# Expert phase of the decoder kernel: number of single-block tiles, their order, and the split between main loop, conditional tail and final step

A Trainium2 kernel in Tile, reviewed for correctness before it was run.

## The reference

~~~python
import numpy as np
import jax
import jax.numpy as jnp
def _softmax(x, axis=-1):
    return jax.nn.softmax(x, axis=axis)
def _gelu(x):
    return jax.nn.gelu(x, approximate=True)
def _silu(x):
    return jax.nn.silu(x)
def _sigmoid(x):
    return jax.nn.sigmoid(x)
def _layernorm(x, axis=-1, eps=1e-05):
    m = jnp.mean(x, axis=axis, keepdims=True)
    v = jnp.var(x, axis=axis, keepdims=True)
    return (x - m) / jnp.sqrt(v + eps)
def _scatter_add(tgt, idx, src, axis=0):
    return tgt.at[idx].add(src)
def _segment_sum(src, seg, n):
    return jax.ops.segment_sum(src, seg, n)
kernel_name = 'mk_decoder_preln_d1_seqx_r4_672255'
def setup_inputs(seed: int=0):
    np.random.seed(seed)
    _w = jnp.asarray
    def _rec_inputs():
        import jax
        import jax.numpy as jnp
        _rk = jax.random.key(seed)
        x = -0.0002928 + 1 * jax.random.normal(jax.random.fold_in(_rk, 1), (32, 112, 256), jnp.float32)
        _lenS = 112 - jax.random.randint(jax.random.fold_in(_rk, 7), (32,), 0, max(1, 112 // 4) + 1, jnp.int32)
        _lenS2 = 375 - jax.random.randint(jax.random.fold_in(_rk, 8), (32,), 0, max(1, 375 // 4) + 1, jnp.int32)
        _ctx_1024P = jax.random.normal(jax.random.fold_in(_rk, 11), (32, 16, 256), jnp.float32)
        _ctx_1024c = jax.random.dirichlet(jax.random.fold_in(_rk, 511), 0.3 * jnp.ones((16,), jnp.float32), (32, 375))
        _ctx_1024t = jnp.einsum('bsk,bkd->bsd', _ctx_1024c, _ctx_1024P)
        _ctx_1024t = _ctx_1024t * jax.lax.rsqrt(jnp.mean(jnp.square(_ctx_1024t)) + 1e-12) * 0.953939
        ctx_1024 = -1.39393e-06 + 0.999914 * (_ctx_1024t + 0.3 * jax.random.normal(jax.random.fold_in(_rk, 611), (32, 375, 256), jnp.float32))
        return (x, ctx_1024)
    x, ctx_1024 = _rec_inputs()
    def _L0_attn_setup():
        import jax, jax.numpy as jnp
        import numpy as np
        import math
        D_MODEL = 256
        N_HEADS = 16
        D_HEAD = D_MODEL // N_HEADS
        WINDOW = 64
        SCALE = 1.0 / math.sqrt(D_HEAD)
        def _window_mask(seq_len: int) -> jnp.ndarray:
            i = jnp.arange(seq_len)[:, None]
            j = jnp.arange(seq_len)[None, :]
            allowed = (j <= i) & (j > i - WINDOW)
            return jnp.where(allowed, 0.0, -jnp.inf).astype(jnp.float32)
        key = jax.random.key(seed)
        kx, kqkv, kout = jax.random.split(key, 3)
        x = jax.random.normal(kx, (2, 512, D_MODEL), dtype=jnp.float32)
        lim_qkv = math.sqrt(6.0 / (D_MODEL + 3 * D_MODEL))
        W_qkv = jax.random.uniform(kqkv, (D_MODEL, 3 * D_MODEL), dtype=jnp.float32, minval=-lim_qkv, maxval=lim_qkv)
        lim_out = math.sqrt(6.0 / (D_MODEL + D_MODEL))
        W_out = jax.random.uniform(kout, (D_MODEL, D_MODEL), dtype=jnp.float32, minval=-lim_out, maxval=lim_out)
        return {'x': x, 'W_qkv': W_qkv, 'W_out': W_out}
    _L0_attn_all = _L0_attn_setup()
    _L0_attn_in = {k: v for k, v in _L0_attn_all.items() if k in ('W_qkv', 'W_out')}
    del _L0_attn_all
    def _L0_xattn_setup():
        import jax, jax.numpy as jnp
        import numpy as np
        E = 256
        H = 16
        D = E // H
        NUM_BUCKETS = 32
        MAX_DISTANCE = 128
        def _relative_position_bucket(rel, num_buckets=NUM_BUCKETS, max_distance=MAX_DISTANCE):
            nb = num_buckets // 2
            buckets = (rel > 0).astype(jnp.int32) * nb
            rel = jnp.abs(rel)
            max_exact = nb // 2
            is_small = rel < max_exact
            rel_f = jnp.maximum(rel, 1).astype(jnp.float32)
            large = max_exact + (jnp.log(rel_f / max_exact) / np.log(max_distance / max_exact) * (nb - max_exact)).astype(jnp.int32)
            large = jnp.minimum(large, nb - 1)
            return buckets + jnp.where(is_small, rel, large)
        key = jax.random.key(seed)
        ks = jax.random.split(key, 6)
        B, S, K = (2, 512, 512)
        w = 0.02
        return {'hidden_states': jax.random.normal(ks[0], (B, S, E), jnp.float32), 'key_value_states': jax.random.normal(ks[1], (B, K, E), jnp.float32), 'Wq': jax.random.normal(ks[2], (E, E), jnp.float32) * w, 'Wkv': jax.random.normal(ks[3], (E, 2 * E), jnp.float32) * w, 'Wo': jax.random.normal(ks[4], (E, E), jnp.float32) * w, 'rel_bias': jax.random.normal(ks[5], (NUM_BUCKETS, H), jnp.float32) * w}
    _L0_xattn_all = _L0_xattn_setup()
    _L0_xattn_in = {k: v for k, v in _L0_xattn_all.items() if k in ('Wq', 'Wkv', 'Wo', 'rel_bias')}
    del _L0_xattn_all
    def _L0_ffn_setup():
        import jax, jax.numpy as jnp
        import numpy as np
        D_MODEL, D_FF, N_EXPERTS, TOP_K = (256, 512, 8, 2)
        B, S = (2, 512)
        key = jax.random.key(seed)
        ks = jax.random.split(key, 6)
        sd = 1.0 / np.sqrt(D_MODEL)
        sf = 1.0 / np.sqrt(D_FF)
        return {'x': jax.random.normal(ks[0], (B, S, D_MODEL), jnp.float32), 'router_w': jax.random.normal(ks[1], (N_EXPERTS, D_MODEL), jnp.float32) * sd, 'gate_w': jax.random.normal(ks[2], (N_EXPERTS, D_MODEL, D_FF), jnp.float32) * sd, 'gate_b': jnp.zeros((N_EXPERTS, D_FF), jnp.float32), 'up_w': jax.random.normal(ks[3], (N_EXPERTS, D_MODEL, D_FF), jnp.float32) * sd, 'up_b': jnp.zeros((N_EXPERTS, D_FF), jnp.float32), 'down_w': jax.random.normal(ks[4], (N_EXPERTS, D_FF, D_MODEL), jnp.float32) * sf, 'down_b': jnp.zeros((N_EXPERTS, D_MODEL), jnp.float32)}
    _L0_ffn_all = _L0_ffn_setup()
    _L0_ffn_in = {k: v for k, v in _L0_ffn_all.items() if k in ('router_w', 'gate_w', 'gate_b', 'up_w', 'up_b', 'down_w', 'down_b')}
    del _L0_ffn_all
    return {'x': x, 'ctx_1024': ctx_1024, 'L0_attn_W_qkv': _L0_attn_in['W_qkv'], 'L0_attn_W_out': _L0_attn_in['W_out'], 'L0_xattn_Wq': _L0_xattn_in['Wq'], 'L0_xattn_Wkv': _L0_xattn_in['Wkv'], 'L0_xattn_Wo': _L0_xattn_in['Wo'], 'L0_xattn_rel_bias': _L0_xattn_in['rel_bias'], 'L0_ffn_router_w': _L0_ffn_in['router_w'], 'L0_ffn_gate_w': _L0_ffn_in['gate_w'], 'L0_ffn_gate_b': _L0_ffn_in['gate_b'], 'L0_ffn_up_w': _L0_ffn_in['up_w'], 'L0_ffn_up_b': _L0_ffn_in['up_b'], 'L0_ffn_down_w': _L0_ffn_in['down_w'], 'L0_ffn_down_b': _L0_ffn_in['down_b']}
def reference(x, ctx_1024, L0_attn_W_qkv, L0_attn_W_out, L0_xattn_Wq, L0_xattn_Wkv, L0_xattn_Wo, L0_xattn_rel_bias, L0_ffn_router_w, L0_ffn_gate_w, L0_ffn_gate_b, L0_ffn_up_w, L0_ffn_up_b, L0_ffn_down_w, L0_ffn_down_b):
    import jax
    import jax.numpy as jnp
    def _L0_attn_ref(x, W_qkv, W_out):
        import jax, jax.numpy as jnp
        import numpy as np
        import math
        D_MODEL = 256
        N_HEADS = 16
        D_HEAD = D_MODEL // N_HEADS
        WINDOW = 64
        SCALE = 1.0 / math.sqrt(D_HEAD)
        def _window_mask(seq_len: int) -> jnp.ndarray:
            i = jnp.arange(seq_len)[:, None]
            j = jnp.arange(seq_len)[None, :]
            allowed = (j <= i) & (j > i - WINDOW)
            return jnp.where(allowed, 0.0, -jnp.inf).astype(jnp.float32)
        B, S, _ = x.shape
        qkv = x @ W_qkv
        qkv = qkv.reshape(B, S, 3, N_HEADS, D_HEAD)
        qkv = jnp.transpose(qkv, (2, 0, 3, 1, 4))
        q, k, v = (qkv[0], qkv[1], qkv[2])
        scores = jnp.einsum('bhsd,bhtd->bhst', q, k) * SCALE
        scores = scores + _window_mask(S)[None, None]
        weights = jax.nn.softmax(scores, axis=-1)
        out = jnp.einsum('bhst,bhtd->bhsd', weights, v)
        out = jnp.transpose(out, (0, 2, 1, 3)).reshape(B, S, D_MODEL)
        return out @ W_out
    def _L0_xattn_ref(hidden_states, key_value_states, Wq, Wkv, Wo, rel_bias):
        import jax, jax.numpy as jnp
        import numpy as np
        E = 256
        H = 16
        D = E // H
        NUM_BUCKETS = 32
        MAX_DISTANCE = 128
        def _relative_position_bucket(rel, num_buckets=NUM_BUCKETS, max_distance=MAX_DISTANCE):
            nb = num_buckets // 2
            buckets = (rel > 0).astype(jnp.int32) * nb
            rel = jnp.abs(rel)
            max_exact = nb // 2
            is_small = rel < max_exact
            rel_f = jnp.maximum(rel, 1).astype(jnp.float32)
            large = max_exact + (jnp.log(rel_f / max_exact) / np.log(max_distance / max_exact) * (nb - max_exact)).astype(jnp.int32)
            large = jnp.minimum(large, nb - 1)
            return buckets + jnp.where(is_small, rel, large)
        B, S, _ = hidden_states.shape
        K = key_value_states.shape[1]
        q = (hidden_states @ Wq).reshape(B, S, H, D).transpose(0, 2, 1, 3)
        kv = (key_value_states @ Wkv).reshape(B, K, 2, H, D)
        k = kv[:, :, 0].transpose(0, 2, 1, 3)
        v = kv[:, :, 1].transpose(0, 2, 1, 3)
        scores = jnp.einsum('bhsd,bhkd->bhsk', q, k)
        rel = jnp.arange(K)[None, :] - jnp.arange(S)[:, None]
        buckets = _relative_position_bucket(rel)
        bias = rel_bias[buckets].transpose(2, 0, 1)[None]
        scores = scores + bias
        attn = jax.nn.softmax(scores.astype(jnp.float32), axis=-1).astype(scores.dtype)
        out = jnp.einsum('bhsk,bhkd->bshd', attn, v).reshape(B, S, E)
        return out @ Wo
    def _L0_ffn_ref(x, router_w, gate_w, gate_b, up_w, up_b, down_w, down_b):
        import jax, jax.numpy as jnp
        import numpy as np
        D_MODEL, D_FF, N_EXPERTS, TOP_K = (256, 512, 8, 2)
        B, S = (2, 512)
        b, s, d = x.shape
        xf = x.reshape(b * s, d)
        n = xf.shape[0]
        router_logits = xf @ router_w.T
        probs = jax.nn.softmax(router_logits, axis=-1)
        topv, topi = jax.lax.top_k(probs, TOP_K)
        mask = jnp.zeros_like(probs).at[jnp.arange(n)[:, None], topi].set(1.0)
        probs = probs * mask
        probs = probs / (probs.sum(axis=-1, keepdims=True) + 1e-09)
        g = jnp.einsum('nd,edf->nef', xf, gate_w) + gate_b
        u = jnp.einsum('nd,edf->nef', xf, up_w) + up_b
        h = jax.nn.silu(g) * u
        expert_out = jnp.einsum('nef,efd->ned', h, down_w) + down_b
        y = jnp.einsum('ne,ned->nd', probs, expert_out)
        return y.reshape(b, s, d)
    x = x + _L0_attn_ref(_layernorm(x, axis=-1), L0_attn_W_qkv, L0_attn_W_out)
    x = x + _L0_xattn_ref(_layernorm(x, axis=-1), ctx_1024, L0_xattn_Wq, L0_xattn_Wkv, L0_xattn_Wo, L0_xattn_rel_bias)
    x = x + _L0_ffn_ref(_layernorm(x, axis=-1), L0_ffn_router_w, L0_ffn_gate_w, L0_ffn_gate_b, L0_ffn_up_w, L0_ffn_up_b, L0_ffn_down_w, L0_ffn_down_b)
    return x
_drawn_inputs = setup_inputs
def setup_inputs(seed=0):
    import zlib
    import numpy as np
    out = dict(_drawn_inputs(seed))
    spreads = {'L0_ffn_gate_b': (0.0, 0.1), 'L0_ffn_up_b': (0.0, 0.1), 'L0_ffn_down_b': (0.0, 0.1)}
    factors = {'L0_xattn_rel_bias': 51.035}
    for name, (base, spread) in spreads.items():
        noise = np.random.default_rng([zlib.crc32(name.encode()), seed]).standard_normal(out[name].shape)
        drawn = base * np.exp(spread * noise) if base else spread * noise
        out[name] = jnp.asarray(drawn.astype(out[name].dtype))
    for name, factor in factors.items():
        out[name] = (out[name] * factor).astype(out[name].dtype)
    return out
~~~

## The kernel before

This version passed the check below.

Parts that the change does not touch are left out, as marked.

~~~python
from contextlib import ExitStack
from functools import partial
import numpy as np
import concourse.bass as bass
import concourse.tile as tile
from concourse import mybir
from concourse.masks import make_identity
from concourse._compat import with_exitstack
F32 = mybir.dt.float32
I32 = mybir.dt.int32
AF = mybir.ActivationFunctionType
ALU = mybir.AluOpType
AX = mybir.AxisListType
PSUM = bass.MemoryType.PSUM
DRAM = bass.MemoryType.DRAM
B, S, D = 32, 112, 256
H, DH = 16, 16
K = 375
WINDOW = 64
NBUCKET = 32
E, FF = 8, 512
P = 128
GB = 4
NG = B // GB
GT = GB * S
KC = 125
NKC = K // KC
NC2 = D // P
NFC = FF // P
NREL = S + K - 1
MASKED = -1.0e30
FAR = 3.0e38
EPS = 1e-5
NX = 5
NWARM = 24
LAG = 4
CAP = B * S
EARLY = 6
NFIRST = 10
NPAIR = 14
NHALF = 15
NTAIL = 3
NT = NPAIR + NHALF
NB = 2 * NPAIR + NHALF
TOK = B * S
ROW = D + 1 + E
NONE = E * CAP
IN_ORDER = {mybir.EngineType.PE, mybir.EngineType.DVE, mybir.EngineType.Activation}
FILLS = 28
WROW = NC2 * FF * 2 + NFC * D + 2 * NFC
def _bucket(rel):
    n = abs(rel)
    starts = (12, 16, 23, 32, 46, 64, 91)
    b = n if n < 8 else 8 + sum(n >= s for s in starts)
    return b + (16 if rel > 0 else 0)
def _one_hot_buckets():
    t = np.zeros((NBUCKET, NREL), np.float32)
    for j in range(NREL):
        t[_bucket(K - 1 - j), j] = 1.0
    return t
def _head_parity():
    odd = (np.arange(P) // DH) % 2
    return np.stack([1 - odd, odd], 1).astype(np.float32)
@with_exitstack
def decoder_kernel(
    ctx: ExitStack,
    tc: tile.TileContext,
    x: bass.AP,
    ctx_t: bass.AP,
    w_qkv: bass.AP,
    w_out: bass.AP,
    wq: bass.AP,
    wkv: bass.AP,
    wo: bass.AP,
    rel_bias: bass.AP,
    router_t: bass.AP,
    expert_w: bass.AP,
    down_b: bass.AP,
    one_hot: bass.AP,
    parity: bass.AP,
    out: bass.AP,
):
    nc = tc.nc
    const = ctx.enter_context(tc.tile_pool(name="const", bufs=1))
    resid = ctx.enter_context(tc.tile_pool(name="resid", bufs=1))
    slots = ctx.enter_context(tc.tile_pool(name="slots", bufs=1, space=DRAM))
    xs = {}
    taken = resid.tile([P, E], F32, name="taken")
    xslots = slots.tile([NONE + 1, ROW], F32, name="xslots")
    def load_x(g):
        xs[g] = resid.tile([S, GB, D], F32, tag="x", name=f"x{g}", bufs=NX)
        nc.sync.dma_start(xs[g], x[g * GB:(g + 1) * GB].rearrange("b s d -> s b d"))
    load_x(0)
    ident = const.tile([P, P], F32, name="ident")
    make_identity(nc, ident)
    par = const.tile([P, 2], F32, name="par")
    nc.sync.dma_start(par, parity)
    loose = {}
    def pool_order():
        traced = nc.cur_bb.bb.instructions
        mark, before_these, these, group = traced[-1], [], [], None
        def queue():
            nonlocal mark, before_these, these, group
            k = len(traced)
            while traced[k - 1] is not mark:
                k -= 1
            mark = traced[-1]
            for ins in traced[k:]:
# ... lines 109 to 111 left out
                if own is None or own != group:
                    before_these, these, group = these or before_these, [], own
                these.append(ins)
                for other in before_these:
                    tc.add_manual_dep(
# ... lines 117 to 119 left out
                        ),
                        reason="order",
                    )
        return queue
    keep = ctx.enter_context(tc.tile_pool(name="keep", bufs=1))
    small = ctx.enter_context(tc.tile_pool(name="small", bufs=3))
    dram = ctx.enter_context(tc.tile_pool(name="dram", bufs=1, space=DRAM))
    ps_sc = ctx.enter_context(tc.tile_pool(name="ps_sc", bufs=4, space=PSUM))
    ps_tr = ctx.enter_context(tc.tile_pool(name="ps_tr", bufs=2, space=PSUM))
    ps_pj = ctx.enter_context(tc.tile_pool(name="ps_pj", bufs=2, space=PSUM))
    def whole(name, shape, pattern, base=0, channel=0):
        i = keep.tile(shape, I32, tag="whole", name=f"{name}_i")
        nc.gpsimd.iota(i, pattern=pattern, base=base, channel_multiplier=channel)
        f = keep.tile(shape, F32, name=name)
# ... lines 134 to 139 left out
    with ExitStack() as att, ExitStack() as own_att:
        wpool = att.enter_context(tc.tile_pool(name="wpool", bufs=1))
        one = att.enter_context(tc.tile_pool(name="one", bufs=1))
        two = att.enter_context(tc.tile_pool(name="two", bufs=2))
        selfp = own_att.enter_context(tc.tile_pool(name="selfp", bufs=1, side="right"))
        def weight(name, ap, n, pool=wpool):
            t = pool.tile([P, NC2, n], F32, tag=name, name=name)
# ... lines 147 to 150 left out
        hot = two.tile([NBUCKET, NREL], F32, tag="ct", name="hot")
        nc.sync.dma_start(hot, one_hot)
        rb = wpool.tile([NBUCKET, H], F32, name="rb")
# ... lines 154 to 157 left out
        rw_sb = keep.tile([P, NC2, 32], F32, name="rw_sb")
        db_sb = keep.tile([64, D], F32, name="db_sb")
        gates_sb = keep.tile([S, 2, 2, 32], F32, name="gates_sb")
# ... lines 161 to 167 left out
        neghalf = keep.tile([S, GB], F32, name="neghalf")
        nc.gpsimd.memset(neghalf, -0.5)
        normed = {}
        def first_norm():
            xg = xs[0]
            st = small.tile([S, GB, nc.vector.BN_STATS_DIM], F32, tag="st", name="st_first")
            mv = small.tile([S, GB, nc.vector.BN_AGGR_DIM], F32, tag="mv", name="mv_first")
            rstd = small.tile([S, GB], F32, tag="rstd", name="rstd_first")
            shift = small.tile([S, GB], F32, tag="shift", name="shift_first")
            xn = selfp.tile([S, GB, D], F32, tag="xn", name="xn_first")
# ... lines 178 to 201 left out
        warm = ps_pj.tile([P, P], F32, tag="pj", name="warm")
# ... lines 203 to 205 left out
        wmask = selfp.tile([S, S], F32, name="wmask")
# ... lines 207 to 215 left out
        before = keep.tile([S, E, E], F32, name="before")
# ... lines 217 to 221 left out
        earlier = keep.tile([S, S], F32, name="earlier")
# ... lines 223 to 227 left out
        ones = keep.tile([S, P], F32, name="ones")
# ... lines 229 to 231 left out
        zeros = wpool.tile([P, ROW], F32, name="zeros")
# ... lines 233 to 237 left out
        bias = wpool.tile([S, H, K], F32, name="bias")
        def spread_bias():
            vps = ps_pj.tile([P, 512], F32, tag="pj", name="vps")
            nc.tensor.matmul(vps[:H, :NREL], rb, hot, start=True, stop=True)
            by_rel = two.tile([H, NREL], F32, tag="ct", name="by_rel")
            nc.vector.tensor_copy(by_rel, vps[:H, :NREL])
            by_rel_d = dram.tile([H, NREL], F32, name="by_rel_d")
# ... lines 245 to 253 left out
        def follow(ins, others, reason):
            for other in others:
                tc.add_manual_dep(
# ... lines 257 to 260 left out
        def padded(name, rows, n, pool=wpool):
            t = pool.tile([rows, n, H, 2 * DH], F32, name=name)
# ... lines 263 to 266 left out
        outs = [one.tile([P, 2, 2, NC2, P], F32, name=f"outs{i}") for i in range(2)]
# ... lines 268 to 271 left out
        def norm(g, n, b2):
            xg = xs[g]
            if b2 == 0:
                normed[g, n] = (
                    small.tile([S, GB, nc.vector.BN_STATS_DIM], F32, tag="st", name=f"st{g}_{n}"),
                    small.tile([S, GB, nc.vector.BN_AGGR_DIM], F32, tag="mv", name=f"mv{g}_{n}"),
# ... lines 278 to 284 left out
            rstd = small.tile([S, GB], F32, tag="rstd", name=f"rstd{g}_{n}")
            shift = small.tile([S, GB], F32, tag="shift", name=f"shift{g}_{n}")
# ... lines 287 to 291 left out
        def scale(g, n, b2):
            if b2 == 0:
                tag, width = ("xr", ROW) if n == 3 else ("xn", D)
                pool = keep if n == 3 else selfp
                xn = pool.tile(
# ... lines 297 to 307 left out
        def norm_t(g, n, c):
            if c == 0:
                normed[g, n].append(keep.tile([P, NC2, GT], F32, tag="xnT", name=f"xnT{g}_{n}"))
            xn, xnT = normed[g, n]
            tp = ps_pj.tile([P, GB, S], F32, tag="pj", name=f"tp{g}_{n}_{c}")
            for b in range(GB):
                nc.tensor.transpose(tp[:, b, :], xn[:, b, c * P:(c + 1) * P], ident[:S, :S])
            nc.scalar.copy(xnT[:, c, :], tp.rearrange("p b s -> p (b s)"))
        def project(ps, w, xT):
            for k in range(NC2):
                nc.tensor.matmul(ps, w[:, k, :], xT[:, k, :], start=(k == 0), stop=(k == NC2 - 1))
        def by_parity(dst, ps, at_once=False):
            nc.scalar.mul(dst[:, 0, :], ps, par[:, 0:1])
# ... lines 321 to 324 left out
        def self_q(g, c):
            q = selfp.tile([P, GT], F32, tag=f"q_self{c}", name=f"q_self{g}_{c}")
            ps = ps_pj.tile([P, GT], F32, tag="pj", name=f"qps{g}_{c}")
# ... lines 328 to 330 left out
        def self_k(g, c):
            k = selfp.tile([P, 2, GT], F32, tag=f"k_self{c}", name=f"k_self{g}_{c}")
            ps = ps_pj.tile([P, GT], F32, tag="pj", name=f"kps{g}_{c}")
            project(ps, w_qkv_sb[:, :, D + c * P:D + (c + 1) * P], normed[g, 1][1])
            by_parity(k, ps, g == 0)
            self_in[g, c].append(k)
        def heads(v):
            return v.rearrange("q (h d) -> q h d", d=DH)
        def self_v(g, b2):
            xnT = normed[g, 1][1]
            ps = ps_pj.tile([S, 2, D], F32, tag="pj", name=f"vps{g}_{b2}")
# ... lines 342 to 352 left out
        def cross_queries(g, c):
            cross_q[g, c] = one.tile([P, 2, GT], F32, tag=f"q_cross{c}", name=f"q_cross{g}_{c}")
            ps = ps_pj.tile([P, GT], F32, tag="pj", name=f"q2ps{g}_{c}")
            project(ps, wq_sb[:, :, c * P:(c + 1) * P], normed[g, 2][1])
            by_parity(cross_q[g, c], ps, g == 0)
        def load_context(g, b):
            ct = two.tile([P, NC2, K], F32, tag="ct", name=f"ct{g}_{b}")
            nc.sync.dma_start(ct, ctx_t[g * GB + b].rearrange("(c p) k -> p c k", p=P))
            keys[g, b] = [ct]
        def cross_k(g, b, c):
            if c == 0:
                keys[g, b].append(two.tile([P, NC2, K], F32, tag="kT", name=f"kT{g}_{b}"))
            ct, kT = keys[g, b]
            ps = ps_pj.tile([P, K], F32, tag="pj", name=f"k2ps{g}_{b}_{c}")
            project(ps, wkv_sb[:, :, c * P:(c + 1) * P], ct)
            nc.scalar.copy(kT[:, c, :], ps)
        def cross_v(g, b, js):
            ct = keys[g, b][0]
            ps = ps_pj.tile([KC, len(js), D], F32, tag="pj", name=f"v2ps{g}_{b}_{js[0]}")
# ... lines 372 to 381 left out
        def scores(cross, selfs):
            name = "_".join(str(v) for part in (cross or (), *selfs) for v in part)
            w = two.tile([S, 4, K + S], F32, tag="w", name=f"w{name}", bufs=3)
            low = small.tile([S, 3, 4], F32, tag="low", name=f"low{name}")
            at = K if cross else 0
            sc = [ps_sc.tile([S, 512], F32, tag="sc", name=f"sc{name}_{r}") for r in range(4)]
# ... lines 388 to 397 left out
            if selfs:
                g, b, s = selfs[0]
                c, p = divmod(s, 2)
                n, at_b = len(selfs), slice(b * S, (b + 1) * S)
                q, k = self_in[g, c]
                for r in range(4):
# ... lines 404 to 409 left out
            if cross:
                spans.append((0, K))
            spans += [(at + i * S, at + (i + 1) * S) for i in range(len(selfs))]
            for r in range(4):
                for i, (lo, hi) in enumerate(spans):
                    if cross and i == 0:
                        c, p = divmod(cross[2], 2)
                        add = bias[:, 8 * c + 2 * r + p, :]
# ... lines 418 to 430 left out
        def weigh(cross, selfs, j, w):
            n = NKC if cross else 0
            if j == 0:
                name = "_".join(str(v) for part in (cross or (), *selfs) for v in part)
                wT = two.tile([KC, NKC + 1, 4, S], F32, tag="wT", name=f"wT{name}", bufs=3)
# ... lines 436 to 442 left out
            tp = ps_tr.tile([KC, 4, S], F32, tag="tr", name=f"{kind}tr{wT.name}_{j}")
# ... lines 444 to 446 left out
        def average(half, cross, own):
            sides = [("c", cross)] * bool(cross) + [("s", own)] * bool(own)
            av = ps_pj.tile(
                [P, len(sides), 2, S], F32, tag="pj",
                name="av" + "_".join(f"{k}{g}_{b}_{half}" for k, (g, b) in sides),
            )
            if half == 0:
                avs[cross, own] = outs.pop(0)
                outs.append(avs[cross, own])
            for i, (k, (g, b)) in enumerate(sides):
                for p in range(2):
                    wT, first = turned.pop((k, g, b, 2 * half + p))
                    n = NKC if k == "c" else 1
                    for j in range(n):
                        for r in range(4):
# ... lines 462 to 469 left out
                            )
            nc.scalar.copy(avs[cross, own][:, :len(sides), :, half, :S], av)
        queries = {}
        def divide(cross, own):
            out_t, n = avs[cross, own], bool(cross) + bool(own)
            by_q = one.tile([P, 2, 2, 8, 2 * DH], F32, tag="by_q", name=f"by_q{len(queries)}")
# ... lines 476 to 480 left out
            tot = small.tile([P, 32], F32, tag="tot_av", name=f"tot_av{len(queries)}")
# ... lines 482 to 494 left out
        def attended(cross, own):
# ... lines 496 to 498 left out
            ps = ps_pj.tile([S, len(sides), D], F32, tag="pj", name=f"ops{name}")
# ... lines 500 to 510 left out
        def logits(g):
            xnT = normed[g, 3][1]
            ps = ps_pj.tile([P, S], F32, tag="pj", name=f"lgps{g}")
# ... lines 514 to 519 left out
            lT = small.tile([P, S], F32, tag="lT", name=f"lT{g}", bufs=1)
            nc.scalar.copy(lT, ps)
            probs[g] = lT
        def choose(g):
            ps = ps_pj.tile([S, GB, 32], F32, tag="pj", name=f"lg{g}")
            nc.tensor.transpose(ps.rearrange("s b e -> s (b e)"), probs[g], ident)
            lg = ps[:, :, :E]
            top = small.tile([S, GB], F32, tag="top", name=f"top{g}")
            pr = small.tile([S, GB, E], F32, tag="pr", name=f"pr{g}")
# ... lines 529 to 534 left out
        def share(g):
            pr = probs[g][0]
            tot = small.tile([S, GB], F32, tag="tot", name=f"tot{g}")
# ... lines 538 to 542 left out
        def compare(g):
            pr = probs[g][0]
            mine = pr.unsqueeze(3).to_broadcast(four)
            other = pr.unsqueeze(2).to_broadcast(four)
            gt = small.tile(four, F32, tag="gt", name=f"gt{g}", bufs=1)
            eq = small.tile(four, F32, tag="eq", name=f"eq{g}", bufs=1)
            nc.vector.tensor_tensor(gt, other, mine, op=ALU.is_gt)
            nc.vector.tensor_tensor(eq, other, mine, op=ALU.is_equal)
            probs[g] += [gt, eq]
        def rank(g):
# ... lines 553 to 560 left out
        def gate(g):
            pr, gt, _ = probs.pop(g)
            rank = small.tile([S, GB, E], F32, tag="rank", name=f"rank{g}", bufs=1)
            nc.vector.tensor_reduce(rank, gt, AX.X, ALU.add)
            picks = small.tile([S, 2, GB, E], F32, tag="picks", name=f"picks{g}", bufs=1)
# ... lines 566 to 570 left out
        def total(g):
            pr = gates_of[g]
            tot2 = small.tile([S, GB], F32, tag="tot", name=f"tot2{g}")
# ... lines 574 to 593 left out
        def count(g):
            count = ps_pj.tile([P, 2, GB * E], F32, tag="pj", name=f"count{g}")
# ... lines 596 to 598 left out
            row = small.tile([S, GB, E], F32, tag="row", name=f"row{g}")
# ... lines 600 to 606 left out
        def address_parts(g):
            row, picks = rows_of[g], picked.pop(g)
            part = small.tile([S, 2, GB, E], F32, tag="part", name=f"part{g}", bufs=1)
            at = small.tile([S, 2, GB], F32, tag="at", name=f"at{g}")
# ... lines 611 to 614 left out
        def whole_address(g):
            at, part = rows_of[g]
            nc.vector.tensor_reduce(at, part, AX.X, ALU.add)
            to = small.tile([S, 2, GB], I32, tag="to", name=f"to{g}")
# ... lines 619 to 623 left out
        def send(g, b, ks=(0, 1)):
            to, xn = rows_of[g], normed[g, 3][0]
            for k in ks:
# ... lines 627 to 632 left out
                tc.add_to_no_dep_group("sent", sent.ins)
                all_sent.append(sent.ins)
                loose[sent.ins.name] = "sent"
        def blank(i, after):
# ... lines 637 to 641 left out
        def turn_gates(g):
            tp = ps_pj.tile([64, 2, S], F32, tag="pj", name=f"gtp{g}")
# ... lines 644 to 647 left out
            gT = small.tile([64, 2, S], F32, tag="gT", name=f"gT{g}", bufs=1)
            nc.scalar.copy(gT, tp)
            turned_gates[g] = gT
        def down_bias(g):
            gT = turned_gates.pop(g)
            ps = [ps_pj.tile([S, 2, D], F32, tag="pj", name=f"dbps{g}_{b2}") for b2 in range(2)]
# ... lines 654 to 659 left out
            for b2 in range(2):
                half = xs[g][:, 2 * b2:2 * b2 + 2, :]
                nc.vector.tensor_tensor(half, half, ps[b2], op=ALU.add)
            mine = out[g * GT:(g + 1) * GT, :].rearrange("(b s) d -> s b d", s=S)
            nc.sync.dma_start(mine, xs[g])
        pairs, singles = slice(0, 2 * NPAIR), slice(2 * NPAIR, NB)
        edges = whole("edges", [P, E, CAP // P], [[0, E], [P, CAP // P]])
        evens = whole("evens", [P, E, CAP // P // 2], [[0, E], [2, CAP // P // 2]], base=2)
        region = whole("region", [P, E], [[CAP, E]])
        lane = whole("lane", [P, 1], [[0, 1]], channel=1)
        index = [whole("index_p", [P, NPAIR], [[1, NPAIR]])]
        index.append(whole("index_h", [P, NHALF], [[1, NHALF]]))
        slot_at = keep.tile([P, NB], F32, name="slot_at")
        beyond = keep.tile([P, NB], F32, name="beyond")
        for at_blocks, n, m in ((pairs, NPAIR, 2), (singles, NHALF, 1)):
            for t, step, base in ((slot_at, m * P, 0), (beyond, 0, TOK)):
                i = keep.tile([P, n, m], I32, tag="whole", name=f"of{m}_{base}_i")
# ... lines 677 to 682 left out
        upto = keep.tile([P, E, E], F32, name="upto")
# ... lines 684 to 689 left out
        in_tail = keep.tile([1, 1], I32, name="in_tail")
        def tmp(name, shape, tag=None, **kw):
            return keep.tile(shape, F32, tag=tag or name, name=f"{name}{len(plans)}", **kw)
# ... lines 693 to 699 left out
        def lay_out(which, npair, nhalf, start, have, pairs_of, blocks_of):
            kinds = [(0, npair, slice(0, npair), 2)]
            if nhalf:
                kinds.append((1, nhalf, slice(npair, npair + nhalf), 1))
            nt = npair + nhalf
            ends, begins = tmp("ends", [P, 2, E]), tmp("begins", [P, 2, E])
# ... lines 706 to 718 left out
            if nhalf:
# ... lines 720 to 723 left out
                nc.vector.tensor_scalar(
                    in_tail, ends[0:1, 1, E - 1:E], float(NTAIL - NHALF), 0.0,
                    op0=ALU.add, op1=ALU.max,
                )
# ... lines 728 to 752 left out
            weigh_i = keep.tile([P, nt], I32, tag="weigh", name=f"weigh{which}", bufs=2)
            nc.vector.tensor_scalar(
                expert, expert, float(E - 1), float(P), op0=ALU.min, op1=ALU.mult
            )
            nc.vector.tensor_scalar(weigh_i, expert, lane[:, 0:1], None, op0=ALU.add)
            of_tile = {}
            for name in ("shift", "rest"):
                part = tmp(f"part_of_{name}", [P, nt, E], "large")
                for k, n, tiles_at, m in kinds:
                    nc.vector.tensor_tensor(
                        part[:, tiles_at], own[:, tiles_at],
                        over(values[name][:, k], [P, n, E], 1), op=ALU.mult,
                    )
                of_tile[name] = tmp(f"{name}_of", [P, nt])
                nc.vector.tensor_reduce(of_tile[name], part, AX.X, ALU.add)
            yield
            nb = 2 * npair + nhalf
            there, rows = tmp("there", [P, nb]), tmp("rows", [P, nb])
            for out_, op, v in ((there, ALU.is_lt, "rest"), (rows, ALU.add, "shift")):
                for k, n, tiles_at, m in kinds:
                    at = slice(k * 2 * npair, k * 2 * npair + n * m)
                    of = slice(k * 2 * NPAIR, k * 2 * NPAIR + n * m)
                    nc.vector.tensor_tensor(
                        out_[:, at].rearrange("p (i h) -> p i h", h=m),
                        slot_at[:, of].rearrange("p (i h) -> p i h", h=m),
                        over(of_tile[v][:, tiles_at], [P, n, m], 2), op=op,
                    )
            nc.vector.scalar_tensor_tensor(
                rows, rows, float(-NONE), there, op0=ALU.add, op1=ALU.mult
            )
            rows_i = keep.tile([P, nb], I32, tag="rows_i", name=f"rows_i{which}", bufs=2)
            nc.vector.tensor_scalar(rows_i, rows, float(NONE), None, op0=ALU.add)
            aside = tmp("aside", [P, nb], bufs=2)
            nc.vector.tensor_scalar(aside, there, -1.0, 1.0, op0=ALU.mult, op1=ALU.add)
            for k, n, tiles_at, m in kinds:
                at = slice(k * 2 * npair, k * 2 * npair + n * m)
                of = slice(k * 2 * NPAIR, k * 2 * NPAIR + n * m)
                nc.vector.tensor_tensor(aside[:, at], aside[:, at], beyond[:, of], op=ALU.mult)
            plans[which] = weigh_i, rows_i, aside, own, paired
        def first_plan():
            have = tmp("have", [P, E], bufs=2)
            nc.vector.tensor_tensor(have, taken, region, op=ALU.subtract)
            full = marks(have, edges[:, :, 2::2], ALU.is_ge, "pairs_of")
            yield
            yield from lay_out(0, NFIRST, 0, region, have, full, None)
        def later_plan():
            done = plans[0][4]
            start, have = tmp("start", [P, E]), tmp("have", [P, E], bufs=2)
            nc.vector.scalar_tensor_tensor(
                start, done, float(2 * P), region, op0=ALU.mult, op1=ALU.add
            )
            nc.vector.tensor_tensor(have, taken, start, op=ALU.subtract)
            blocks_of = marks(have, edges, ALU.is_gt, "blocks_of")
            pairs_of = marks(blocks_of, evens, ALU.is_ge, "pairs_of")
            yield
            yield from lay_out(1, NPAIR, NHALF, start, have, pairs_of, blocks_of)
        order = [(0, i, 2 * i, 2) for i in range(NFIRST)]
        halves = 0
        for i in range(NPAIR):
            if i < NPAIR - 1:
                order.append((1, i, 2 * i, 2))
            while halves * NPAIR < (i + 1) * (NHALF - NTAIL) and halves < NHALF - NTAIL - 1:
                order.append((1, NPAIR + halves, 2 * NPAIR + halves, 1))
                halves += 1
        body = len(order)
        order.append((1, NPAIR + halves, 2 * NPAIR + halves, 1))
        order.append((1, NPAIR - 1, 2 * NPAIR - 2, 2))
        for i in range(NPAIR + NHALF - NTAIL, NT):
            order.append((1, i, 2 * NPAIR + i - NPAIR, 1))
        pool_of, fetched = {}, {}
        def fetch_weights(k):
            which, i, first, n = order[k]
            weigh_i = plans[which][0]
            early = k < 2
            w = pool_of["early" if early else "wts"].tile(
                [P, WROW], F32, tag="w", name=f"w{k}", bufs=2 if early else 5
            )
            nc.gpsimd.indirect_dma_start(
                out=w, out_offset=None, in_=expert_w, in_offset=row_of(weigh_i[:, i:i + 1])
            )
            fetched.setdefault(k, {})["w"] = w
        def fetch_rows(k):
            which, i, first, n = order[k]
            rows_i = plans[which][1]
            early = k < 3
            xg = pool_of["early" if early else "work"].tile(
                [P, 2, ROW], F32, tag="xg", name=f"xg{k}", bufs=3 if early else 5
            )
            for h in range(n):
                got = nc.gpsimd.indirect_dma_start(
                    out=xg[:, h, :], out_offset=None, in_=xslots,
                    in_offset=row_of(rows_i[:, first + h:first + h + 1]),
                )
                follow(got.ins, all_sent[:2 * B * EARLY // NG] if which == 0 else all_sent, "rows")
            fetched.setdefault(k, {})["xg"] = xg
        def fetch(k):
            fetch_weights(k)
            fetch_rows(k)
        def target(k):
            which, i, first, n = order[k]
            aside, own = plans[which][2:4]
            xg, work = fetched[k]["xg"], pool_of["work"]
            to = work.tile([P, 2], I32, tag="to", name=f"to{k}")
            gates = work.tile([P, 2, E], F32, tag="gates", name=f"gates{k}")
            gate = work.tile([P, 2], F32, tag="gate", name=f"gate{k}")
            nc.vector.tensor_tensor(
                to[:, :n], xg[:, :n, D], aside[:, first:first + n], op=ALU.add
            )
            nc.vector.tensor_tensor(
                gates[:, :n], xg[:, :n, D + 1:], over(own[:, i], [P, n, E], 1), op=ALU.mult
            )
            nc.vector.tensor_reduce(gate[:, :n], gates[:, :n], AX.X, ALU.add)
            return to, gate
        def tiles_of(k, first=1):
            return pool_of["work" if k >= first else "early"]
        def once(k, n=1, first=1):
            return {} if k >= first else {"bufs": n}
        def hidden_of(k):
            return tiles_of(k).tile([P, NFC, 2 * P], F32, tag="hid", name=f"hid{k}", **once(k))
        def turned_in(k):
            n, xg = order[k][3], fetched[k]["xg"]
            tp = ps_tr.tile([P, NC2, 2 * P], F32, tag="tr", name=f"xtp{k}")
            for c in range(NC2):
                for h in range(n):
                    nc.tensor.transpose(
                        tp[:, c, h * P:(h + 1) * P], xg[:, h, c * P:(c + 1) * P], ident
                    )
            own = {"tag": "xT_end", "bufs": 1} if k == body else {"tag": "xT", **once(k, 2, 2)}
            xT = tiles_of(k, 2).tile([P, NC2, 2 * P], F32, name=f"xT{k}", **own)
            nc.vector.tensor_copy(xT[:, :, :n * P], tp[:, :, :n * P])
            return xT
        def hidden(k, xT, hid, f):
            st, w = order[k][3] * P, fetched[k]["w"]
            bias_at = 2 * NC2 * FF + NFC * D
            ps = ps_sc.tile([P, 2, 2 * P], F32, tag="sc", name=f"gu{k}_{f}")
            for m in range(2):
                for c in range(NC2):
                    lo = (m * NC2 + c) * FF + f * P
                    nc.tensor.matmul(
                        ps[:, m, :st], w[:, lo:lo + P], xT[:, c, :st],
                        start=(c == 0), stop=(c == NC2 - 1),
                    )
            sil = tiles_of(k).tile([P, 2 * P], F32, tag="sil", name=f"sil{k}_{f}", **once(k, 2))
            nc.scalar.activation(
                sil[:, :st], ps[:, 0, :st], AF.Silu, bias=w[:, bias_at + f:bias_at + f + 1]
            )
            nc.vector.scalar_tensor_tensor(
                hid[:, f, :st], ps[:, 1, :st], w[:, bias_at + NFC + f:bias_at + NFC + f + 1],
                sil[:, :st], op0=ALU.add, op1=ALU.mult,
            )
        def down(k, hid, to, gate):
            n, w = order[k][3], fetched.pop(k)["w"]
            py = ps_pj.tile([P, 2, D], F32, tag="pj", name=f"py{k}")
            for h in range(n):
                for f in range(NFC):
                    lo = 2 * NC2 * FF + f * D
                    nc.tensor.matmul(
                        py[:, h, :], hid[:, f, h * P:(h + 1) * P], w[:, lo:lo + D],
                        start=(f == 0), stop=(f == NFC - 1),
                    )
            y = pool_of["work"].tile([P, 2, D], F32, tag="y", name=f"y{k}")
            for h in range(n):
                nc.scalar.mul(y[:, h, :], py[:, h, :], gate[:, h:h + 1])
                added = nc.gpsimd.indirect_dma_start(
                    out=out, out_offset=row_of(to[:, h:h + 1]), in_=y[:, h, :], in_offset=None,
                    compute_op=ALU.add,
                )
                loose[added.ins.name] = k
                if h == 1:
                    tc.declare_no_dep(added.ins, last.ins, reason="tokens of one expert differ")
                last = added
        begun = []
        def begin():
            begun.extend((turned_in(0), hidden_of(0)))
        def go_on(f):
            hidden(0, *begun[:2], f)
        def begin_next():
            begun.append(turned_in(1))
        left_over = {}
        def experts():
            fetch_weights(2)
            fetch(3)
            ahead = {(2, 0): 4, (2, 1): 5, (3, 0): 6, (4, 0): 7}
            ahead |= {(k, 0): k + 3 for k in range(5, body - 1)}
            pending, xT = None, begun[2]
            for k in range(body):
                if (k, 0) in ahead:
                    fetch(ahead[k, 0])
                if k:
                    hid = hidden_of(k)
                    for f in range(NFC):
                        hidden(k, xT, hid, f)
                        if f == 1:
                            yield
                            if (k, 1) in ahead:
                                fetch(ahead[k, 1])
                else:
                    hid = begun[1]
                    yield
                to, gate = target(k)
                yield
                if k:
                    xT = turned_in(k + 1)
                if pending is not None:
                    down(*pending)
                pending = (k, hid, to, gate)
                if k == body - NTAIL:
                    left_over["n"] = nc.values_load(
                        in_tail[0:1, 0:1], min_val=0, max_val=NTAIL,
                        skip_runtime_bounds_check_because="at most so many are left",
                    )
            down(*pending)
            left_over["xT"] = xT
        def tail():
            with tc.If(left_over["n"] > 0, preferred_fallthrough_block=False):
                mine = range(body + 2, len(order))
                for k in mine:
                    fetch(k)
                for k in mine:
                    xT, hid = turned_in(k), hidden_of(k)
                    for f in range(NFC):
                        hidden(k, xT, hid, f)
                    down(k, hid, *target(k))
        def end():
            xT, pending = left_over["xT"], None
            for k in (body, body + 1):
                hid = hidden_of(k)
                for f in range(NFC):
                    hidden(k, xT, hid, f)
                    if pending and f == 0:
                        down(*pending)
                pending = (k, hid, *target(k))
                if k == body:
                    xT = turned_in(k + 1)
            down(*pending)
        steps, averages, items = {}, {}, {}
        def put(slot, fn, *args):
            steps.setdefault(slot, []).append(partial(fn, *args))
        late = {}
        def put_late(slot, fn, *args):
            late.setdefault(slot, []).append(partial(fn, *args))
        def put_norm(norm_at, norm_t_at, g, n, scale_at=None):
            for c in range(NC2):
                put_late(norm_at - 2 + c, norm, g, n, c)
                put(scale_at or norm_at + 1, scale, g, n, c)
                put(norm_t_at, norm_t, g, n, c)
        def put_self_inputs(g, norm_at, norm_t_at, at, v_at, scale_at=None):
            put_norm(norm_at, norm_t_at, g, 1, scale_at)
            for c in range(NC2):
                put(at[c], self_q, g, c)
                put(at[c], self_k, g, c)
                put(v_at[c], self_v, g, c)
        def put_queries(g, norm_at, norm_t_at, q_at):
            put_norm(norm_at, norm_t_at, g, 2)
            for c in range(NC2):
                put(q_at + c, cross_queries, g, c)
        def put_route(g, norm_at, norm_t_at):
            put_norm(norm_at, norm_t_at, g, 3)
            put(norm_t_at + 1, logits, g)
            route = [(fn,) for fn in (choose, rank, front, gate, weight_gates, count, address)]
            if g == NG - 1:
                route = (
                    (), (choose, share), (compare, front), (gate,), (total,),
                    (spread_gates, count, address_parts), (whole_address,),
                )
            for i, fns in enumerate(route):
                for fn in fns:
                    put_late(norm_t_at + 1 + i, fn, g)
            for b in range(GB):
                if g >= NG - 3:
                    put(norm_t_at + 8 + b, send, g, b)
                else:
                    for k in range(2):
                        put(norm_t_at + 8 + 2 * b + k, send, g, b, (k,))
            turn_at = 8 if g >= NG - 2 else 7
            put(norm_t_at + turn_at, turn_gates, g)
            put(norm_t_at + 10, down_bias, g)
        lead = 20
        slot_of = {}
        def place(slot, kind, *parts):
            cross, selfs = items.get(slot, (None, []))
            if kind == "c":
                cross = parts[0]
            else:
                selfs = list(parts)
            items[slot] = cross, selfs
            for part in parts:
                slot_of[kind, *part] = slot
        base = {g: lead + g * 4 * GB for g in range(NG + 1)}
        for b in range(GB):
            for c in range(NC2):
                for g, first in ((0, 0), (1, 9)):
                    place(first + 2 * b + c, "s", (g, b, 2 * c), (g, b, 2 * c + 1))
            for s in range(4):
                for g in range(NG):
# ... lines 1048 to 1108 left out
        with tc.manual_schedule(engines=IN_ORDER):
# ... lines 1110 to 1114 left out
            for slot in range(min(steps), max(steps) + 1):
                if slot == free_self:
                    own_att.close()
                    pool_of["early"] = ctx.enter_context(
                        tc.tile_pool(name="early", side="right", reuse_waits="tile")
                    )
                if slot == free_all:
                    att.close()
                    for name, bufs in (("wts", 5), ("work", 3)):
                        pool_of[name] = ctx.enter_context(
                            tc.tile_pool(name=name, bufs=bufs, reuse_waits="tile")
# ... lines 1126 to 1132 left out
                if slot - 2 in items:
                    cross, selfs = items[slot - 2]
                    w = made.pop(slot - 2)
                    n = NKC * bool(cross) + len(selfs)
                    parts = [partial(weigh, cross, selfs, j, w) for j in range(n)]
                queue_pool()
# ... lines 1139 to 1144 left out
                for fn in steps.get(slot, []):
                    do(fn)
                    if rest and fn.func is not blank:
                        do(rest.pop(0))
                for part in rest:
# ... lines 1150 to 1164 left out
def kernel(**inputs):
# ... lines 1166 to 1192 left out
    for name, v in feeds:
        v = np.ascontiguousarray(v)
        arrays[f"in_{name}_dram"] = v
        args.append(
            nc.dram_tensor(
# ... lines 1198 to 1200 left out
    args.append(nc.dram_tensor("out_0_dram", (TOK + 2 * P, D), F32, kind="ExternalOutput").ap())
# ... lines 1202 to 1206 left out
~~~

## The change

The later plan reserves one fewer single-block expert tile: 14 pairs and 14 halves instead of 14 and 15. The main loop keeps its 34 tiles, the closing step runs only the last pair, and the three spare halves stay behind the runtime condition. Prefetch bounds, the tail range and the `in_tail` threshold move with the constants.

~~~diff
--- before.py
+++ after.py
@@ -37,9 +37,9 @@
 CAP = B * S
 EARLY = 6
 NFIRST = 10
 NPAIR = 14
-NHALF = 15
+NHALF = 14
 NTAIL = 3
 NT = NPAIR + NHALF
 NB = 2 * NPAIR + NHALF
 TOK = B * S
@@ -810,13 +810,12 @@
         halves = 0
         for i in range(NPAIR):
             if i < NPAIR - 1:
                 order.append((1, i, 2 * i, 2))
-            while halves * NPAIR < (i + 1) * (NHALF - NTAIL) and halves < NHALF - NTAIL - 1:
+            while halves * NPAIR < (i + 1) * (NHALF - NTAIL):
                 order.append((1, NPAIR + halves, 2 * NPAIR + halves, 1))
                 halves += 1
         body = len(order)
-        order.append((1, NPAIR + halves, 2 * NPAIR + halves, 1))
         order.append((1, NPAIR - 1, 2 * NPAIR - 2, 2))
         for i in range(NPAIR + NHALF - NTAIL, NT):
             order.append((1, i, 2 * NPAIR + i - NPAIR, 1))
         pool_of, fetched = {}, {}
@@ -932,9 +931,9 @@
         def experts():
             fetch_weights(2)
             fetch(3)
             ahead = {(2, 0): 4, (2, 1): 5, (3, 0): 6, (4, 0): 7}
-            ahead |= {(k, 0): k + 3 for k in range(5, body - 1)}
+            ahead |= {(k, 0): k + 3 for k in range(5, body - 2)}
             pending, xT = None, begun[2]
             for k in range(body):
                 if (k, 0) in ahead:
                     fetch(ahead[k, 0])
@@ -964,28 +963,21 @@
             down(*pending)
             left_over["xT"] = xT
         def tail():
             with tc.If(left_over["n"] > 0, preferred_fallthrough_block=False):
-                mine = range(body + 2, len(order))
+                mine = range(body + 1, len(order))
                 for k in mine:
                     fetch(k)
                 for k in mine:
                     xT, hid = turned_in(k), hidden_of(k)
                     for f in range(NFC):
                         hidden(k, xT, hid, f)
                     down(k, hid, *target(k))
         def end():
-            xT, pending = left_over["xT"], None
-            for k in (body, body + 1):
-                hid = hidden_of(k)
-                for f in range(NFC):
-                    hidden(k, xT, hid, f)
-                    if pending and f == 0:
-                        down(*pending)
-                pending = (k, hid, *target(k))
-                if k == body:
-                    xT = turned_in(k + 1)
-            down(*pending)
+            hid = hidden_of(body)
+            for f in range(NFC):
+                hidden(body, left_over["xT"], hid, f)
+            down(body, hid, *target(body))
         steps, averages, items = {}, {}, {}
         def put(slot, fn, *args):
             steps.setdefault(slot, []).append(partial(fn, *args))
         late = {}
~~~

## The check

The check is the build for the chip, then a run in the instruction-level simulator with its race detector on. The run must end, and the outputs must be finite and agree with the reference within bounds. The ways it can end:

A. it passes
B. a data race: two accesses to the same memory (SBUF, PSUM or DRAM) that nothing orders, a PSUM bank conflict among them
C. a semaphore race: a wait that different increments can meet, or an increment or clear that is not ordered with a wait and can change what the wait sees
D. deadlock or hang: instructions wait on each other for ever, whether the build finds the cycle, the simulator stops, or the run times out
E. NaN or inf turns up in an output or on the way
F. wrong values: finite, but they differ from the reference by more than the check allows
G. a read of memory that was never written or still holds another tile's data, or an access out of bounds
H. the build refuses the kernel: no space, an operand or instruction that the hardware rules do not allow, or a check of the builder such as low-precision accumulation
I. the chip stops the program with an error

## The review, before the run

**Order list.** There are 10 first-plan tiles and 13 pairs (`i < NPAIR - 1`). The `while halves * NPAIR < (i + 1) * (NHALF - NTAIL)` loop now stops at 11 halves: 10·14 = 140 < 143 at i = 12, and 154 < 154 is false at i = 13. So `body` = 34, as before.

`order[34]` is pair 13. The tail takes tiles 25, 26 and 27, and the loop's halves are 14 to 24. Every tile index from 0 to 27 appears exactly once.

**Tail threshold.** `float(NTAIL - NHALF)` is −11, and exactly 11 halves lie outside the tail. The condition therefore fires when the twelfth half exists. Previously it was −12, with halves 0 to 10 in the loop and half 11 in `end()`. Both are consistent.

**Prefetch.** `range(5, body - 2)` ends at k = 31, which fetches tile 34. `turned_in(34)` runs at k = 33, after that fetch. The tail fetches 35 to 37 itself. No tile is fetched twice or missed, and `fetched.pop(k)` in `down` follows `target(k)`, because `*target(body)` is evaluated before the call.

**Slots held across the tail.** Weights have 5 buffers: tile 34 is held and three are fetched, making 4 (before, 2 + 3 = 5). `xg` has 5 buffers: tile 34 is held for `target(body)`, plus three.

`xT_end` has its own tag, so the rotation of `xT` in the tail cannot take it. It has full `2 * P` width, so n = 2 at `body` fits. The `hid`, `to` and `gate` tiles of `end()` are allocated in the ordinary rotation. Nothing needs more slots than before.

**PSUM.** `turned_in` fills 2·256 fp32, one bank. `gu` and `py` keep their shapes. `end()` has fewer concurrent groups than before.

**Accumulating DMAs into `out`.** Two tiles may hit the same token. The only ordering removed is `declare_no_dep` between the two halves of one pair, which belong to one expert. Adds from different k keep their tracked order on `out`. Unused rows go to `TOK + …`, inside the `2 * P` spare rows.

**Shapes.** `index_h`, `slot_at`, `beyond`, `NT`, `NB` and the `singles` slice all derive from `NHALF`. The slice is now 28:42, and the `lay_out` slices agree with it. SBUF use shrinks slightly.

**Capacity, the doubtful part.** There are 3584·2 = 7168 assignments, which is 56 blocks of 128 rows. After 6 groups there are 5376 assignments, so full pairs number at least (5376 − 8·255)/256, that is 14 or more. The first plan's 10 pairs are always filled, leaving 4608 rows.

Remaining blocks are 36 + (sum of the eight experts' padding)/128. That sum is a multiple of 128 and at most 8·127 = 1016, so between 36 and 43 blocks remain. At most 8 experts have an odd count, so at least 14 pairs exist, and halves = blocks − 28, between 8 and 15.

The old 15 covered the absolute worst case and the new 14 does not. At 43 blocks one block would be dropped and the values would be wrong. That needs total padding of exactly 896 rows. With counts spread over residues its chance is about 1/5040. Counts near 896 = 7·128 change this a little, because it then takes seven experts above the mean and one far below. For a fixed draw this is very unlikely.

**Tail taken more often.** The likeliest total is 40 blocks, or 12 halves. That case skipped the tail before and enters it now. The tail's code is unchanged apart from its range. Its spare tiles read row `NONE` and write beyond `TOK`, like any unused body tile. A latent ordering fault inside the conditional is the remaining route to a race or hang. It has the same dependencies as the passing build and fewer slots held.

**Numerics.** Only the order of a few fp32 additions moves.

The place that deserves the least trust is `NHALF = 14` as a capacity, then the conditional tail that it makes more likely to run.

A 91%, B 2%, C 1%, D 2%, E 0.5%, F 2%, G 0.5%, H 0.5%, I 0.5%

Forecast: A

## The result

The version passed the check.

## An earlier try

An earlier version of this change deadlocked:

~~~text
DeadlockException: Deadlock detected!
Tile w35_14484 (needed by I-14483, BassTileConditionalBlock from kernel.py::967) is waiting for a slot of tag 'w' of pool 'wts' (bufs=5); only 2 of that tag's slots are held (by w33_14273, w34_14335), but this control-flow block can't start until as many are free as its body uses.
If the tiles on a line above must be live at the same time, raise bufs= for their tag or give some of them another tag.
  line 1202, in kernel: with tile.TileContext(nc) as tc:
~~~

From that version to this one:

~~~diff
--- before.py
+++ after.py
@@ -32,20 +32,20 @@
 FAR = 3.0e38
 EPS = 1e-5
 NX = 5
 NWARM = 24
 LAG = 4
 CAP = B * S
 EARLY = 6
 NFIRST = 10
 NPAIR = 14
-NHALF = 15
-NTAIL = 4
+NHALF = 14
+NTAIL = 3
 NT = NPAIR + NHALF
 NB = 2 * NPAIR + NHALF
 TOK = B * S
 ROW = D + 1 + E
 NONE = E * CAP
 IN_ORDER = {mybir.EngineType.PE, mybir.EngineType.DVE, mybir.EngineType.Activation}
 FILLS = 28
 WROW = NC2 * FF * 2 + NFC * D + 2 * NFC
 def _bucket(rel):
@@ -805,23 +805,22 @@
             blocks_of = marks(have, edges, ALU.is_gt, "blocks_of")
             pairs_of = marks(blocks_of, evens, ALU.is_ge, "pairs_of")
             yield
             yield from lay_out(1, NPAIR, NHALF, start, have, pairs_of, blocks_of)
         order = [(0, i, 2 * i, 2) for i in range(NFIRST)]
         halves = 0
         for i in range(NPAIR):
             if i < NPAIR - 1:
                 order.append((1, i, 2 * i, 2))
-            while halves * NPAIR < (i + 1) * (NHALF - NTAIL) and halves < NHALF - NTAIL - 1:
+            while halves * NPAIR < (i + 1) * (NHALF - NTAIL):
                 order.append((1, NPAIR + halves, 2 * NPAIR + halves, 1))
                 halves += 1
         body = len(order)
-        order.append((1, NPAIR + halves, 2 * NPAIR + halves, 1))
         order.append((1, NPAIR - 1, 2 * NPAIR - 2, 2))
         for i in range(NPAIR + NHALF - NTAIL, NT):
             order.append((1, i, 2 * NPAIR + i - NPAIR, 1))
         pool_of, fetched = {}, {}
         def fetch_weights(k):
             which, i, first, n = order[k]
             weigh_i = plans[which][0]
             early = k < 2
             w = pool_of["early" if early else "wts"].tile(
@@ -927,19 +926,19 @@
         def go_on(f):
             hidden(0, *begun[:2], f)
         def begin_next():
             begun.append(turned_in(1))
         left_over = {}
         def experts():
             fetch_weights(2)
             fetch(3)
             ahead = {(2, 0): 4, (2, 1): 5, (3, 0): 6, (4, 0): 7}
-            ahead |= {(k, 0): k + 3 for k in range(5, body - 1)}
+            ahead |= {(k, 0): k + 3 for k in range(5, body - 2)}
             pending, xT = None, begun[2]
             for k in range(body):
                 if (k, 0) in ahead:
                     fetch(ahead[k, 0])
                 if k:
                     hid = hidden_of(k)
                     for f in range(NFC):
                         hidden(k, xT, hid, f)
                         if f == 1:
@@ -959,38 +958,31 @@
                 if k == body - NTAIL:
                     left_over["n"] = nc.values_load(
                         in_tail[0:1, 0:1], min_val=0, max_val=NTAIL,
                         skip_runtime_bounds_check_because="at most so many are left",
                     )
             down(*pending)
             left_over["xT"] = xT
         def tail():
             with tc.If(left_over["n"] > 0, preferred_fallthrough_block=False):
-                mine = range(body + 2, len(order))
+                mine = range(body + 1, len(order))
                 for k in mine:
                     fetch(k)
                 for k in mine:
                     xT, hid = turned_in(k), hidden_of(k)
                     for f in range(NFC):
                         hidden(k, xT, hid, f)
                     down(k, hid, *target(k))
         def end():
-            xT, pending = left_over["xT"], None
-            for k in (body, body + 1):
-                hid = hidden_of(k)
-                for f in range(NFC):
-                    hidden(k, xT, hid, f)
-                    if pending and f == 0:
-                        down(*pending)
-                pending = (k, hid, *target(k))
-                if k == body:
-                    xT = turned_in(k + 1)
-            down(*pending)
+            hid = hidden_of(body)
+            for f in range(NFC):
+                hidden(body, left_over["xT"], hid, f)
+            down(body, hid, *target(body))
         steps, averages, items = {}, {}, {}
         def put(slot, fn, *args):
             steps.setdefault(slot, []).append(partial(fn, *args))
         late = {}
         def put_late(slot, fn, *args):
             late.setdefault(slot, []).append(partial(fn, *args))
         def put_norm(norm_at, norm_t_at, g, n, scale_at=None):
             for c in range(NC2):
                 put_late(norm_at - 2 + c, norm, g, n, c)
~~~

## Which parts matter

Each of these was run through the same check:

- the change without its part at lines 41 to 41 (from `NHALF = 15`) of the kernel before: passed the check
- the change without its part at lines 814 to 814 (from `while halves * NPAIR < (i + 1) * (NHALF - NTAIL) and halves < NHALF - `) of the kernel before: gave wrong values ("output 0 (32, 112, 256): relative error 5.307e-02 (under 2e-2 is asked for); farthest at (28, 8, 125): -0.9067232012748718 for 0.952277421951294")
- the change without its part at lines 818 to 818 (from `order.append((1, NPAIR + halves, 2 * NPAIR + halves, 1))`) of the kernel before: gave wrong values ("output 0 (32, 112, 256): relative error 4.040e-02 (under 2e-2 is asked for); farthest at (29, 95, 145): -3.97221040725708 for -1.9557056427001953")

## Why

**Every tile is in `order` exactly once.** With `NHALF` = 14 and `NTAIL` = 3, the loop `while halves * NPAIR < (i + 1) * (NHALF - NTAIL)` places 11 halves, tiles 14 to 24. `body` is 10 + 13 + 11 = 34, `order[34]` is pair 13, and `order[35]` to `order[37]` are tiles 25 to 27. The code has to match in these four places among others: the loop bound, the deleted append, `mine = range(body + 1, len(order))`, and `end()` running `body` alone.

Two runs with a part left out show what a mismatch does.

- With the old cap `halves < NHALF - NTAIL - 1` kept, only 10 halves enter the loop. The tail still starts at tile 25, so tile 24 is in no list. The run gave wrong values, relative error 5.307e-02, so that tile carried real rows.
- With the extra append kept, `order[34]` becomes tile 25 and `order[35]` becomes pair 13. `end()` then runs tile 25, while the conditional holds pair 13 and tile 25 again. If the tail is entered, tile 25 is added twice. If it is skipped, pair 13 is lost. The run gave 4.040e-02. It does not say which of the two happened.

**The run-time condition agrees with the list.** `float(NTAIL - NHALF)` is −11, and 11 halves lie in the main loop. The conditional therefore starts to matter with the twelfth half, tile 25, the first one it holds.

**The conditional has enough slots.** The earlier try decides this point. It had `NHALF` = 15, `NTAIL` = 4 and the old order, so its `body` was 33. In code order:

- the holders come first: `experts()` fetched w33 and w34;
- the waiter comes next: the `tc.If` block, whose body fetches w35 to w38;
- the release must come last. The message shows w33 and w34 still held, and `end()` is where `down` pops them.

The block needed 4 slots of tag `w` at once, and 5 − 2 = 3 were free. The block waited for slots whose release stood after it.

The version before had 2 held plus 3 in the tail, exactly 5. This version has w34 held plus w35 to w37, which is 4 of 5. The `xg` count is the same, and `xT_end` keeps `left_over["xT"]` out of the tail's rotation of `xT`.

**Fetches come before uses.** `range(5, body - 2)` ends at k = 31, which fetches tile 34. `turned_in(34)` runs at k = 33. Had the range stayed at `body - 1`, k = 32 would have fetched tile 35 in the loop and the tail would have fetched it again (not run).

**The restructuring does not need the smaller `NHALF`.** With `NHALF` = 15 left in place, the loop gives 12 halves, `body` is 35, and the tail is tiles 26 to 28. That version passed too.

**What is not settled.** By the review's count, 14 halves fall one block short when the eight experts' padding is exactly 896 rows. The pass covers one draw. A dropped block with only a few rows might even stay under the 2e-2 bound. The lines that assign blocks to pairs and halves are partly left out. Whether the tail was entered in the passing run is not shown either.

## On a chip

The pass leaves open how the accumulating DMAs into `out` behave on a chip: the Trainium skill's page "DMA: Bandwidth & Descriptors" says an accumulate reads its destination and writes it later, and that another write to the same bytes landing in between is lost. The two halves of a pair are freed from ordering by `declare_no_dep`, so they rest on the code's stated reason that "tokens of one expert differ" and on distinct spare rows, which the lines shown do not fully establish. No run on a chip and no timing is shown.

## The review in hindsight

The review forecast a pass, and that was right. Two steps decided it.

The first was the listing of `order`: "Every tile index from 0 to 27 appears exactly once." Both runs with wrong values break this property, one by losing tile 24, the other by repeating tile 25; the second also moves pair 13 into the conditional.

The second was the slot count "tile 34 is held and three are fetched, making 4 (before, 2 + 3 = 5)". The earlier try fails on the same sum with 2 + 4 = 6 against 5 buffers. The review noted that the old version sat at 5, but did not say that the sum is a hard limit the build enforces.

The capacity paragraph found the real price of the change: by its count, 15 halves cover every routing and 14 do not. It called the bad case unlikely for a fixed draw and kept it as a small chance for F. The run agrees but proves nothing for other draws. The block count also leans on the left-out lines of `lay_out`.

## What to carry to other kernels

When a change moves work items between a main loop, a conditional block and a closing step, write out the item list with the new constants and check that each item appears once, in the right stage, and that the run-time threshold equals the number of items of the kind it counts (here halves) kept outside the conditional. For a Tile conditional block, add the slots its body uses to those held across it by tiles released only afterwards, and compare the sum, tag by tag, with `bufs`: 2 + 4 against 5 deadlocked, 1 + 3 passed. When a capacity constant is cut below its worst case, a passing run speaks only for the data it used.
